# A change to a kernel

A Trainium2 kernel in Tile. Each change is traced through the code before it is run; then its result is given, and at the end why.

## The inputs

From the reference program:

~~~python
kernel_name = 'mk_adj_resnorm_d2_adj_512_b98d68'
def setup_inputs(seed: int = 0):
    np.random.seed(seed)
    _w = jnp.asarray
    def _rec_inputs():
        import jax
        import jax.numpy as jnp
        _gk = jax.random.key(seed)
        x = -0.0002928 + 1 * jax.random.normal(jax.random.fold_in(_gk, 1), (32, 512, 512), jnp.float32)
        _a = jax.random.bernoulli(jax.random.fold_in(_gk, 2), 0.0625, (512, 512))
        _a = jnp.logical_or(_a, jnp.swapaxes(_a, -1, -2))
        _a = jnp.logical_or(_a, jnp.eye(512, dtype=bool))
        _af = _a.astype(jnp.float32)
        adj = _af
        return x, adj
    x, adj = _rec_inputs()
    def _L0_gnn_setup():
        import jax, jax.numpy as jnp
        import numpy as np
        B, N, D = (4, 2048, 512)
        H, HD = (8, 64)
        key = jax.random.key(seed)
        ks = jax.random.split(key, 6)
        x = jax.random.normal(ks[0], (B, N, D), dtype=jnp.float32)
        adj = (jax.random.uniform(ks[1], (N, N)) < 0.1).astype(jnp.float32)
        adj = jnp.maximum(adj, jnp.eye(N, dtype=jnp.float32))
        s = 0.02
        Wq = jax.random.normal(ks[2], (D, H * HD), dtype=jnp.float32) * s
        Wk = jax.random.normal(ks[3], (D, H * HD), dtype=jnp.float32) * s
        Wv = jax.random.normal(ks[4], (D, H * HD), dtype=jnp.float32) * s
        bq = jnp.zeros((H * HD,), dtype=jnp.float32)
        bk = jnp.zeros((H * HD,), dtype=jnp.float32)
        bv = jnp.zeros((H * HD,), dtype=jnp.float32)
        return {'x': x, 'adj': adj, 'Wq': Wq, 'bq': bq, 'Wk': Wk, 'bk': bk, 'Wv': Wv, 'bv': bv}
    _L0_gnn_all = _L0_gnn_setup()
    _L0_gnn_in = {k: v for k, v in _L0_gnn_all.items() if k in ('Wq', 'bq', 'Wk', 'bk', 'Wv', 'bv', )}
    del _L0_gnn_all
    def _L1_gnn_setup():
        import jax, jax.numpy as jnp
        import numpy as np
        B, N, D, O = (8, 4096, 512, 512)
        key = jax.random.key(seed)
        k1, k2, k3, k4 = jax.random.split(key, 4)
        x = jax.random.normal(k1, (B, N, D), dtype=jnp.float32)
        adj = jax.random.uniform(k2, (N, N), dtype=jnp.float32)
        weight = jax.random.normal(k3, (D, O), dtype=jnp.float32) * 0.02
        bias = jax.random.normal(k4, (O,), dtype=jnp.float32) * 0.02
        return {'x': x, 'adj': adj, 'weight': weight, 'bias': bias}
    _L1_gnn_all = _L1_gnn_setup()
    _L1_gnn_in = {k: v for k, v in _L1_gnn_all.items() if k in ('weight', 'bias', )}
    del _L1_gnn_all
    return {
        "x": x,
        "adj": adj,
        "L0_gnn_Wq": _L0_gnn_in["Wq"],
        "L0_gnn_bq": _L0_gnn_in["bq"],
        "L0_gnn_Wk": _L0_gnn_in["Wk"],
        "L0_gnn_bk": _L0_gnn_in["bk"],
        "L0_gnn_Wv": _L0_gnn_in["Wv"],
        "L0_gnn_bv": _L0_gnn_in["bv"],
        "L1_gnn_weight": _L1_gnn_in["weight"],
        "L1_gnn_bias": _L1_gnn_in["bias"],
    }
~~~

## The kernel

This version passes the check below.

~~~python
from contextlib import ExitStack
import concourse.bass as bass
import concourse.tile as tile
from concourse import mybir
from concourse.masks import make_identity
from concourse._compat import with_exitstack
FP = mybir.dt.float32
FR = mybir.dt.float32r
I32 = mybir.dt.int32
U8 = mybir.dt.uint8
AF = mybir.ActivationFunctionType
ALU = mybir.AluOpType
AX = mybir.AxisListType
EPS = 1e-5
NEG = -1.0e9
P = 128
HD = 64
FACTORS = {1: ("A11", "B11"), 2: ("A12", "B21"), 3: ("S4", "B22"), 4: ("A22", "T4"),
           5: ("S1", "T1"), 6: ("S2", "T2"), 7: ("S3", "T3")}
ORDER = (1, 5, 6, 7, 2, 3, 4)
A_AT = {"A11": 0, "A12": 1, "A21": 2, "S3": 2, "A22": 3, "S1": 4, "S2": 5, "S4": 6}
B_AT = {"B11": 0, "B21": 1, "B12": 2, "T3": 2, "B22": 3, "T1": 4, "T2": 5, "T4": 6}
SQ = 32
XIN = 4
GROUP = 4
BOUND = 1.0e20
def load_row(nc, pool, v, name):
    t = pool.tile([P, v.shape[0]], FP, name=name)
    nc.sync.dma_start(t, bass.AP(tensor=v.tensor, offset=v.offset, ap=[[0, P], [1, v.shape[0]]]))
    return t
def load_col(nc, pool, v, name):
    t = pool.tile([P, v.shape[0] // P], FP, name=name)
    nc.sync.dma_start(t, v.rearrange("(c p) -> p c", p=P))
    return t
def load_weight(pool, w, name, queue):
    t = pool.tile([P, w.shape[0] // P, w.shape[1]], FP, name=name)
    queue.dma_start(t, w.rearrange("(c p) f -> p c f", p=P))
    return t
@with_exitstack
def general_kernel(ctx: ExitStack, tc, x, adj, Wq, bq, Wk, bk, Wv, bv, W1, b1, out):
    nc = tc.nc
    B, N, D = x.shape
    H = Wq.shape[1] // HD
    NB, DB = N // P, D // P
    root = float(HD) ** 0.5
    consts = ctx.enter_context(tc.tile_pool(name="g_consts", bufs=1))
    work = ctx.enter_context(tc.tile_pool(name="g_work", bufs=1))
    psum = ctx.enter_context(tc.tile_pool(name="g_psum", bufs=1, space=bass.MemoryType.PSUM))
    ident = consts.tile([P, P], FP, name="g_ident")
    make_identity(nc, ident)
    eps = consts.tile([P, 1], FP, name="g_eps")
    nc.gpsimd.memset(eps, EPS)
    wq = load_weight(consts, Wq, "g_wq", nc.scalar)
    wk = load_weight(consts, Wk, "g_wk", nc.sync)
    wv = load_weight(consts, Wv, "g_wv", nc.scalar)
    w1 = load_weight(consts, W1, "g_w1", nc.scalar)
    bq_c = load_col(nc, consts, bq, "g_bq")
    bk_c = load_col(nc, consts, bk, "g_bk")
    bv_r = load_row(nc, consts, bv, "g_bv")
    b1_r = load_row(nc, consts, b1, "g_b1")
    adj_s = consts.tile([P, NB, N], FP, name="g_adj")
    nc.sync.dma_start(adj_s, adj.rearrange("(c p) m -> p c m", p=P))
    mask = consts.tile([P, NB, N], FP, name="g_mask")
    nc.vector.tensor_scalar(mask, adj_s, 0.0, NEG * root, op0=ALU.is_equal, op1=ALU.mult)
    def transpose(dst, src):
        for c in range(NB):
            pt = psum.tile([P, NB, P], FP, name="g_pt")
            for m in range(NB):
                nc.tensor.transpose(pt[:, m, :], src[:, c, m * P:(m + 1) * P], ident)
            nc.vector.tensor_copy(dst[:, :, c * P:(c + 1) * P], pt)
    def product(dst, left, right, bias=None, col=None):
        for r in range(NB):
            pm = psum.tile([P, N], FP, name="g_pm")
            for d in range(DB):
                nc.tensor.matmul(pm, left[:, d, r * P:(r + 1) * P], right[:, d, :],
                                 start=(d == 0), stop=(d == DB - 1))
            if bias is not None:
                nc.vector.tensor_add(dst[:, r, :], pm, bias)
            elif col is not None:
                nc.vector.tensor_scalar(dst[:, r, :], pm, col[:, r:r + 1], None, op0=ALU.add)
            else:
                nc.vector.tensor_copy(dst[:, r, :], pm)
    def norm(rows):
        stat = work.tile([P, NB, 2], FP, name="g_stat")
        for c in range(NB):
            st = work.tile([P, nc.vector.BN_STATS_DIM], FP, name="g_bnst")
            nc.vector.bn_stats(st, rows[:, c, :])
            nc.vector.bn_aggr(stat[:, c, :], st)
        rstd = work.tile([P, NB], FP, name="g_rstd")
        nc.scalar.activation(rstd, stat[:, :, 1], AF.Sqrt, bias=eps)
        nc.vector.reciprocal(rstd, rstd)
        for c in range(NB):
            nc.vector.tensor_scalar(rows[:, c, :], rows[:, c, :], stat[:, c, 0:1], rstd[:, c:c + 1],
                                    op0=ALU.subtract, op1=ALU.mult)
    adjT = consts.tile([P, NB, N], FP, name="g_adjT")
    transpose(adjT, adj_s)
    with tc.For_i(0, B, 1) as b:
        rows = work.tile([P, NB, D], FP, name="g_x")
        nc.sync.dma_start(rows, x[bass.ds(b, 1)].rearrange("o (c p) d -> p (o c) d", p=P))
        flip = work.tile([P, NB, N], FP, name="g_flip")
        transpose(flip, rows)
        q = work.tile([P, NB, N], FP, name="g_q")
        k = work.tile([P, NB, N], FP, name="g_k")
        v = work.tile([P, NB, D], FP, name="g_v")
        product(q, wq, flip, col=bq_c)
        product(k, wk, flip, col=bk_c)
        product(v, flip, wv, bias=bv_r)
        for c in range(NB):
            for h in range(H):
                lanes, hp = slice((h % 2) * HD, (h % 2 + 1) * HD), h // 2
                ps = psum.tile([P, N], FP, name="g_ps")
                nc.tensor.matmul(ps, q[lanes, hp, c * P:(c + 1) * P], k[lanes, hp, :], start=True, stop=True)
                neg = work.tile([P, N], FP, name="g_neg")
                nmax = work.tile([P, 1], FP, name="g_nmax")
                total = work.tile([P, 1], FP, name="g_sum")
                nc.vector.tensor_tensor_reduce(neg, ps, mask[:, c, :], scale=-1.0 / root, scalar=3.0e38,
                                               op0=ALU.add, op1=ALU.min, accum_out=nmax)
                e = work.tile([P, 1, N], FP, name="g_e")
                nc.scalar.activation(e[:, 0, :], neg, AF.Exp, bias=nmax, scale=-1.0, accum_out=total)
                pt = psum.tile([P, NB, P], FP, name="g_pt")
                for j in range(NB):
                    nc.tensor.transpose(pt[:, j, :], e[:, 0, j * P:(j + 1) * P], ident)
                et = work.tile([P, NB, P], FP, name="g_et")
                nc.vector.tensor_copy(et, pt)
                po = psum.tile([P, HD], FP, name="g_po")
                for j in range(NB):
                    nc.tensor.matmul(po, et[:, j, :], v[:, j, h * HD:(h + 1) * HD],
                                     start=(j == 0), stop=(j == NB - 1))
                nc.vector.reciprocal(total, total)
                att = work.tile([P, HD], FP, name="g_att")
                nc.vector.tensor_scalar(att, po, total, None, op0=ALU.mult)
                row = rows[:, c, h * HD:(h + 1) * HD]
                nc.vector.tensor_add(row, row, att)
        norm(rows)
        y = work.tile([P, NB, N], FP, name="g_flip")
        product(y, rows, adjT)
        for c in range(NB):
            nc.vector.tensor_add(rows[:, c, :], rows[:, c, :], b1_r)
        z = work.tile([P, NB, D], FP, name="g_v")
        product(z, y, w1)
        nc.vector.tensor_add(rows, rows, z)
        norm(rows)
        nc.sync.dma_start(out[bass.ds(b, 1)].rearrange("o (c p) d -> p (o c) d", p=P), rows)
def gnn_resnorm_kernel(tc, *args):
    nc = tc.nc
    with tc.tile_pool(name="verdict", bufs=1) as keep:
        verdict = keep.tile([1, 1], I32, name="verdict")
        fast_kernel(tc, verdict, *args)
        amiss = nc.values_load(verdict[0:1, 0:1], min_val=0, max_val=1,
                               skip_runtime_bounds_check_because="it is a comparison's result, 0 or 1")
        with tc.If(amiss > 0):
            general_kernel(tc, *args)
@with_exitstack
def fast_kernel(ctx: ExitStack, tc, verdict, x, adj, Wq, bq, Wk, bk, Wv, bv, W1, b1, out):
    nc = tc.nc
    B, N, D = x.shape
    H = Wq.shape[1] // HD
    HP = H // 2
    NB = N // P
    DB = D // P
    assert N == 512 and D == 512 and H * HD == D
    root = float(HD) ** 0.5
    consts = ctx.enter_context(tc.tile_pool(name="consts", bufs=1))
    work = ctx.enter_context(tc.tile_pool(name="work", bufs=2))
    psum = ctx.enter_context(tc.tile_pool(name="psum", bufs=1, space=bass.MemoryType.PSUM))
    ctx.enter_context(tc.manual_schedule())
    def bank(*shape):
        return psum.tile([P, *shape], FP, name="bank", tag="bank", bufs=8)
    X, IN = {}, {}
    half = N // 2
    def load(b):
        X[b] = work.tile([P, NB, D], FP, name="xT" if b == B - 1 > 1 else "xs", bufs=1 if b == B - 1 > 1 else 2)
        nc.sync.dma_start(X[b], x[b].rearrange("(c p) d -> p c d", p=P))
    def load_blocks(b):
        for c in range(NB):
            IN[b, c] = work.tile([P, D], FP, name="xin", bufs=XIN)
            nc.sync.dma_start(IN[b, c], x[b, c * P:(c + 1) * P, :])
    def load_squares(b):
        for d in range(DB):
            IN[b, d] = work.tile([P, N // SQ, SQ], FP, name="xin", bufs=XIN)
            for i in range(P // SQ):
                cols = x[b, :, d * P + i * SQ:d * P + (i + 1) * SQ]
                nc.sync.dma_start(IN[b, d][i * SQ:(i + 1) * SQ, :, :], cols.rearrange("(j r) f -> r j f", r=SQ))
    def load_factors(w, name):
        t = consts.tile([P, 7, 2, half], FP, name=name)
        for s in range(2):
            nc.sync.dma_start(t[:, 2 * s:2 * s + 2, :, :].rearrange("p a c f -> p (a c) f"),
                              w[:, s * half:(s + 1) * half].rearrange("(c p) f -> p c f", p=P))
        return t
    load_blocks(0)
    wq = load_factors(Wq, "wq")
    bq_c = load_col(nc, consts, bq, "bq_c")
    wk = load_factors(Wk, "wk")
    bk_c = load_col(nc, consts, bk, "bk_c")
    adj_s = work.tile([P, NB, N], FP, name="yT", bufs=1)
    nc.sync.dma_start(adj_s, adj.rearrange("(c p) m -> p c m", p=P))
    wv = load_factors(Wv, "wv")
    bv_r = load_row(nc, consts, bv, "bv_r")
    if B > 1:
        load_squares(1)
    load(0)
    w1 = load_factors(W1, "w1")
    b1_r = load_row(nc, consts, b1, "b1_r")
    if B > 1:
        load(1)
    ident = consts.tile([P, P], FP, name="ident")
    make_identity(nc, ident)
    ones = consts.tile([P, P // GROUP], FP, name="ones")
    nc.gpsimd.memset(ones, 1.0)
    eps = consts.tile([P, 1], FP, name="eps")
    nc.gpsimd.memset(eps, EPS)
    sums = consts.tile([P, B * (H // GROUP)], FP, name="sums")
    inverses = consts.tile([P, NB, GROUP], FP, name="inverses")
    nc.gpsimd.memset(inverses, 0.0)
    adjT = consts.tile([P, NB, N], FR, name="adjT")
    inexact = consts.tile([P, NB], FP, name="inexact")
    gap = consts.tile([P, NB, N], U8, name="gap")
    def adjacency(c):
        pt = bank(NB, P)
        for m in range(NB):
            nc.tensor.transpose(pt[:, m, :], adj_s[:, c, m * P:(m + 1) * P], ident)
        block = adjT[:, :, c * P:(c + 1) * P]
        nc.vector.tensor_copy(block, pt)
        cut = work.tile([P, NB, P], FP, name="attT")
        nc.vector.tensor_tensor(cut, pt, block.bitcast(FP), op=ALU.not_equal)
        nc.vector.tensor_reduce(inexact[:, c:c + 1], cut, axis=AX.XY, op=ALU.add)
        nc.vector.tensor_scalar(gap[:, :, c * P:(c + 1) * P], pt, 0.0, None, op0=ALU.is_equal)
    XT, QT, KT, V = {}, {}, {}, {}
    def sum_weights(w, n):
        b11, b21, b12, b22, t1, t2, t4 = (w[:, i, :, :] for i in range(7))
        nc.vector.tensor_sub(*((t1, b12, b11), (b12, b22, b12), (t2, b22, t1), (t4, b21, t2))[n])
    def combine(w, bias):
        for n in range(4):
            sum_weights(w, n)
        width = bias.shape[1] // 2
        nc.vector.tensor_sub(bias[:, width:], bias[:, width:], bias[:, :width])
    def combine_rows(t):
        a11, a12, a21, _, s1, s2, s4 = (t[:, i, :, :] for i in range(7))
        nc.gpsimd.tensor_sub(s2, s1, a11)
        nc.gpsimd.tensor_sub(a21, a11, a21)
        nc.gpsimd.tensor_sub(s4, a12, s2)
    def x_transpose(b, c):
        if c == 0:
            XT[b] = work.tile([P, 7, 2, half], FP, name="xT", bufs=1)
        xt = XT[b]
        pt = bank(2, 2, P)
        for d in range(DB):
            nc.tensor.transpose(pt[:, d // 2, d % 2, :], IN[b, c][:, d * P:(d + 1) * P], ident)
        below, cols = c // 2, slice(c % 2 * P, (c % 2 + 1) * P)
        nc.scalar.activation(xt[:, 2 * below:2 * below + 2, :, cols], pt, AF.Copy)
        if below:
            nc.vector.tensor_add(xt[:, A_AT["S1"], :, cols], pt[:, 1, :, :], xt[:, A_AT["A21"], :, cols])
    def turn_squares(b, d):
        if d == 0:
            XT[b] = work.tile([P, 7, 2, half], FP, name="yT" if b == 1 else "xT", bufs=1)
        xt = XT[b]
        nc.vector.transpose(xt[:, d // 2:d // 2 + 3:2, d % 2, :],
                            IN[b, d].rearrange("p j f -> p (j f)").rearrange("p (a n) -> p a n", a=2))
    def sum_rows(b):
        xt = XT[b]
        if b:
            nc.gpsimd.tensor_add(xt[:, A_AT["S1"], :, :], xt[:, A_AT["A21"], :, :], xt[:, A_AT["A22"], :, :])
        combine_rows(xt)
    def block_product(pm, t, w, i, turned=False):
        left, right = FACTORS[i]
        left, right = t[:, A_AT[left], :, :], w[:, B_AT[right], :, :]
        if turned:
            left, right = right, left
        for r in range(2):
            for d in range(2):
                nc.tensor.matmul(pm[:, r, :], left[:, d, r * P:(r + 1) * P], right[:, d, :],
                                 start=(d == 0), stop=(d == 1))
    def project(b, which, i):
        w, bias, store = {"q": (wq, bq_c, QT), "k": (wk, bk_c, KT), "v": (wv, bv_r, V)}[which]
        values = which == "v"
        if i == 1:
            store[b] = [work.tile([P, NB, half] if values else [P, 2, N], FP, name=which, bufs=3 if values else 2) for _ in range(2)]
        if values:
            c11, c12 = (t[:, 0:2, :] for t in store[b])
            c21, c22 = (t[:, 2:4, :] for t in store[b])
        else:
            c11, c12 = (t[:, :, 0:half] for t in store[b])
            c21, c22 = (t[:, :, half:] for t in store[b])
        pm = bank(2, half)
        block_product(pm, XT[b], w, i, turned=not values)
        add = nc.vector.tensor_add
        if i in (1, 5):
            out_, s = (c11, 0) if i == 1 else (c22, 1)
            if values:
                add(out_, pm, bias[:, None, s * half:(s + 1) * half].to_broadcast([P, 2, half]))
            else:
                for r in range(2):
                    nc.scalar.activation(out_[:, r, :], pm[:, r, :], AF.Identity,
                                         bias=bias[:, 2 * s + r:2 * s + r + 1])
        elif i == 6:
            add(c12, pm, c11)
        elif i == 7:
            add(c21, pm, c12)
            nc.gpsimd.tensor_add(c12, c12, c22)
            nc.gpsimd.tensor_add(c22, c22, c21)
        else:
            into = {2: c11, 3: c12, 4: c21}[i]
            add(into, pm, into)
    def flips(b):
        return [(turn_squares if b else x_transpose, b, c) for c in range(NB)] + [(sum_rows, b)] if b < B else []
    def projections(b):
        if b >= B:
            return []
        units = [(project, b, which, i) for which in "qkv" for i in ORDER]
        for n in (5, 12):
            units[n:n + 4] = units[n + 2:n + 4] + units[n:n + 2]
        return units
    STAT, RSTD, SHIFT, HIGH, LOW = {}, {}, {}, {}, {}
    def statistics(b, which, c):
        if b + which not in STAT:
            STAT[b + which] = work.tile([P, 2 * NB, 2], FP, name="stat", bufs=3)
            RSTD[b + which] = work.tile([P, 2 * NB], FP, name="rstd", bufs=3)
            SHIFT[b + which] = work.tile([P, 2 * NB], FP, name="shift", bufs=3)
        st = work.tile([P, nc.vector.BN_STATS_DIM], FP, name="bnst")
        nc.vector.bn_stats(st, X[b][:, c, :])
        nc.vector.bn_aggr(STAT[b + which][:, which * NB + c, :], st)
    def square_root(t, slots):
        nc.scalar.activation(RSTD[t][:, slots], STAT[t][:, slots, 1], AF.Sqrt, bias=eps)
    def invert_root(t, slots):
        rstd = RSTD[t][:, slots]
        nc.vector.reciprocal(rstd, rstd)
        nc.vector.scalar_tensor_tensor(SHIFT[t][:, slots], STAT[t][:, slots, 0], -1.0, rstd,
                                       op0=ALU.mult, op1=ALU.mult)
    def normalise(t, slot):
        row = X[t - slot // NB][:, slot % NB, :]
        nc.scalar.activation(row, row, AF.Identity, bias=SHIFT[t][:, slot:slot + 1],
                             scale=RSTD[t][:, slot:slot + 1])
    def split(b, d):
        high = HIGH[b, d] = work.tile([P, NB, P], FR, name="high")
        low = LOW[b, d] = work.tile([P, NB, P], FR, name="low")
        cols = X[b][:, :, d * P:(d + 1) * P]
        nc.scalar.activation(high, cols, AF.Copy)
        nc.vector.tensor_sub(low, cols, high.bitcast(FP))
        nc.gpsimd.tensor_add(cols, cols, b1_r[:, None, d * P:(d + 1) * P].to_broadcast([P, NB, P]))
    def store(b, blocks=None):
        for c in blocks or ():
            nc.sync.dma_start(out[b, c * P:(c + 1) * P, :], X[b][:, c, :])
        if blocks is None:
            nc.sync.dma_start(out[b].rearrange("(c p) d -> p c d", p=P), X[b])
    def turn_over(b):
        store(b - 2)
        if b < B - 1:
            load(b)
    YT, MIX = {}, {}
    def aggregate(b, d):
        if d == 0:
            YT[b] = work.tile([P, 7, 2, half], FP, name="yT", bufs=1)
        yt = YT[b]
        pm = bank(2, half)
        parts = [part[:, m, :] for part in (LOW.pop((b, d)), HIGH.pop((b, d))) for m in range(NB)]
        for n, part in enumerate(parts):
            nc.tensor.matmul(pm.rearrange("p a n -> p (a n)"), part, adjT[:, n % NB, :],
                             start=(n == 0), stop=(n == 2 * NB - 1))
        nc.scalar.activation(yt[:, d // 2:d // 2 + 3:2, d % 2, :], pm, AF.Copy)
        if d >= 2:
            nc.vector.tensor_add(yt[:, A_AT["S1"], d % 2, :], pm[:, 1, :], yt[:, A_AT["A21"], d % 2, :])
        if d == DB - 1:
            combine_rows(yt)
    def split_rows(b, c):
        high = HIGH[b, c] = work.tile([P, D], FR, name="high")
        low = LOW[b, c] = work.tile([P, D], FR, name="low")
        row = X[b][:, c, :]
        nc.scalar.activation(high, row, AF.Copy)
        nc.vector.tensor_sub(low, row, high.bitcast(FP))
    def add_bias(b, c):
        nc.gpsimd.tensor_add(X[b][:, c, :], X[b][:, c, :], b1_r)
    def aggregate_rows(b):
        yt = YT[b] = work.tile([P, 7, 2, half], FP, name="yT", bufs=1)
        banks = [bank(2, half) for _ in range(DB)]
        for c in range(NB):
            for d, pm in enumerate(banks):
                for part in (LOW[b, c], HIGH[b, c]):
                    nc.tensor.matmul(pm.rearrange("p a n -> p (a n)"), part[:, d * P:(d + 1) * P], adjT[:, c, :],
                                     start=(c == 0 and part is LOW[b, c]), stop=(c == NB - 1 and part is HIGH[b, c]))
        for d, pm in enumerate(banks):
            block = yt[:, d // 2:d // 2 + 3:2, d % 2, :]
            if d % 2:
                nc.vector.tensor_copy(block, pm)
            else:
                nc.scalar.activation(block, pm, AF.Copy)
            if d >= 2:
                nc.vector.tensor_add(yt[:, A_AT["S1"], d % 2, :], pm[:, 1, :], yt[:, A_AT["A21"], d % 2, :])
        combine_rows(yt)
    def convolve(b, i):
        pm = bank(2, half)
        block_product(pm, YT[b], w1, i)
        x11, x12, x21, x22 = (X[b][:, 2 * r:2 * r + 2, s * half:(s + 1) * half] for r in range(2) for s in range(2))
        if i == 1:
            MIX[b] = work.tile([P, 2, half], FP, name="mix", tag="low")
            nc.scalar.activation(MIX[b], pm, AF.Copy)
        if i in (6, 7):
            nc.vector.tensor_add(MIX[b], pm, MIX[b])
            for block in (x12,) if i == 6 else (x21, x22):
                nc.gpsimd.tensor_add(block, block, MIX[b])
        for block in {1: (x11,), 5: (x12, x22), 2: (x11,), 3: (x12,), 4: (x21,)}.get(i, ()):
            nc.vector.tensor_add(block, pm, block)
    def aggregation(b):
        return [[(f, b, d) for d in range(DB)] if b >= 0 else [] for f in (split, aggregate)]
    def convolution(b):
        return [(convolve, b, i) for i in (1, 2, 5, 6, 7, 3, 4)] if b >= 0 else []
    E, ES, AT, TOTAL, INVERSE = {}, {}, {}, {}, {}
    PAIRS = GROUP // 2
    def scores(b, g):
        later = []
        for hp in range(g * PAIRS, (g + 1) * PAIRS):
            for j in range(NB):
                e = E[b, hp, j] = work.tile([P, 2, N], FP, name="e", bufs=8)
                ps = [bank(N) for _ in range(2)]
                for s in range(2):
                    lanes = slice(s * HD, (s + 1) * HD)
                    keys, queries = KT[b][hp // 2][lanes, hp % 2, :], QT[b][hp // 2][lanes, hp % 2, :]
                    nc.tensor.matmul(ps[s], keys[:, j * P:(j + 1) * P], queries, start=True, stop=True)
                for s in range(2):
                    nc.vector.scalar_tensor_tensor(e[:, s, :], gap[:, j, :], NEG * root, ps[s],
                                                   op0=ALU.mult, op1=ALU.add)
                nc.scalar.activation(e, e, AF.Exp, scale=1.0 / root)
            added = [(add_exponentials, b, hp, j) for j in range(1, NB)]
            if hp % PAIRS:
                later = added
            else:
                run(added)
        return later
    def add_exponentials(b, hp, j):
        if j == 1:
            ES[b, hp] = work.tile([P, 2, N], FP, name="es", bufs=PAIRS)
        nc.gpsimd.tensor_add(ES[b, hp], ES[b, hp] if j > 1 else E[b, hp, 0], E[b, hp, j])
    def attend(b, hp):
        po = bank(N)
        for j in range(NB):
            e = E.pop((b, hp, j))
            for s in range(2):
                h = 2 * (hp % 2) + s
                values = V[b][hp // 2][:, j, h * HD:(h + 1) * HD]
                nc.tensor.matmul(po[s * HD:(s + 1) * HD, :], values, e[:, s, :],
                                 start=(j == 0), stop=(j == NB - 1))
        AT[b, hp] = work.tile([P, N], FP, name="attT")
        nc.scalar.activation(AT[b, hp], po, AF.Copy)
    def add_up(b, g):
        width = P // GROUP
        pm = bank(N)
        for h in range(GROUP):
            es = ES[b, (g * GROUP + h) // 2][:, h % 2, :]
            nc.tensor.matmul(pm[h * width:(h + 1) * width, :], ones, es, start=True, stop=True,
                             tile_position=(0, h * width))
        for hp in range(g * PAIRS, (g + 1) * PAIRS):
            ES.pop((b, hp))
        total = TOTAL[b, g] = work.tile([P, N], FP, name="total", bufs=1)
        at = b * (H // GROUP) + g
        nc.scalar.activation(total, pm, AF.Copy, accum_out=sums[:, at:at + 1])
    def invert(b, g):
        total = TOTAL.pop((b, g))
        pt = bank(NB, GROUP, P // GROUP)
        for c in range(NB):
            nc.tensor.transpose(pt[:, c, :, :], total[:, c * P:(c + 1) * P], ident)
        inverse = INVERSE[b, g] = work.tile([P, NB, GROUP], FP, name="inverse")
        nc.vector.reciprocal(inverse, pt[:, :, :, 0])
        nc.gpsimd.tensor_add(inverses, inverses, inverse)
    def residual(b, hp):
        at = AT.pop((b, hp))
        pt = bank(NB, 2, HD)
        for c in range(NB):
            nc.tensor.transpose(pt[:, c, :, :], at[:, c * P:(c + 1) * P], ident)
        first = 2 * hp % GROUP
        inverse = INVERSE[b, 2 * hp // GROUP][:, :, first:first + 2]
        nc.vector.tensor_mul(pt, pt, inverse[:, :, :, None].to_broadcast([P, NB, 2, HD]))
        cols = X[b][:, :, hp * P:(hp + 1) * P]
        nc.vector.tensor_add(cols, pt.rearrange("p c s d -> p c (s d)"), cols)
        if hp == HP - 1 and b < B - 1:
            for c in range(NB):
                statistics(b, 0, c)
    def judge():
        seen = consts.tile([P, 3], FP, name="seen")
        nc.vector.tensor_reduce(seen[:, 0:1], sums, axis=AX.X, op=ALU.add)
        nc.vector.tensor_reduce(seen[:, 1:2], inverses, axis=AX.XY, op=ALU.add)
        nc.vector.tensor_reduce(seen[:, 2:3], inexact, axis=AX.X, op=ALU.add)
        well = consts.tile([P, 3], FP, name="well")
        nc.vector.tensor_scalar(well[:, 0:2], seen[:, 0:2], BOUND, None, op0=ALU.is_le)
        nc.vector.tensor_scalar(well[:, 2:3], seen[:, 2:3], 0.0, None, op0=ALU.is_equal)
        nc.vector.tensor_mul(well[:, 0:1], well[:, 0:1], well[:, 1:2])
        nc.vector.tensor_mul(well[:, 0:1], well[:, 0:1], well[:, 2:3])
        return well[:, 0:1]
    def run(units):
        for unit in units:
            unit[0](*unit[1:])
    run(flips(0))
    combine(wq, bq_c)
    first = projections(0)
    run(first[:5])
    combine(wk, bk_c)
    run(first[5:9])
    combine(wv, bv_r)
    for c in range(NB):
        adjacency(c)
        run(first[9 + c:10 + c])
    run(first[13:17] + flips(1)[:NB] + first[17:] + flips(1)[NB:])
    def norm(t, which):
        if t - which < 0:
            return []
        lo, hi = which * NB, (which + 1) * NB
        return [(square_root, t, slice(lo, hi)), (invert_root, t, slice(lo, hi))] + [
            (normalise, t, slot) for slot in range(lo, hi)]
    def survey(b):
        return [(statistics, b, 1, c) for c in range(NB)] if b >= 0 else []
    def weighed(units):
        weight = {project: 0.5, aggregate: 0.55, x_transpose: 0.13, convolve: 0.5}
        return [(u, weight.get(u[0], 0.0)) for u in units]
    def units_of(b):
        made, turned = projections(b + 1), flips(b + 2)
        splits, gathered = aggregation(b - 1)
        young, old, seen = norm(b - 1, 0), norm(b - 1, 1), survey(b - 2)
        ready = [(turn_over, b)] if b > 1 else []
        if b == B - 1:
            older = convolution(b - 2)
            units = young[:2]
            for k in range(4):
                units += older[k:k + 1] + young[k + 2:k + 3]
            units += older[4:5] + splits[:1] + older[5:6] + splits[1:2] + older[6:]
            for d in range(DB):
                units += gathered[d:d + 1] + splits[d + 2:d + 3]
            units = weighed(units + seen + old + ready)
            return units, [sum(w for _, w in units)] * 2
        if old:
            both = [[(f, b - 1, slice(0, 2 * NB))] for f in (square_root, invert_root)]
            behind = [seen[:2], seen[2:]] + both + [old[2:4], old[4:] + ready] + [[u] for u in young[2:]]
        else:
            behind = [ready] + [[u] for u in young]
        if b == 0:
            behind = [[]] + [[(sum_weights, w1, n)] for n in range(4)]
        behind += [[] for _ in range(11 - len(behind))] + [splits[:1], [], splits[1:2]]
        units = []
        for k, unit in enumerate(made[:16]):
            units += [unit] + (behind[k] if k < len(behind) else [])
        first = sum(w for _, w in weighed(units))
        values = made[16:]
        units += values[:3] + gathered[:1] + splits[2:3] + gathered[1:2] + values[3:] + splits[3:]
        if b == B - 2 > 0:
            units += [(load, B - 1)]
        units += gathered[2:3] + turned[:1] + gathered[3:]
        convolved = convolution(b - 1) if b < B - 2 else []
        for k in range(7):
            units += convolved[k:k + 1] + turned[k + 1:k + 2]
        units = weighed(units)
        return units, [first, sum(w for _, w in units)]
    GROUPS = H // GROUP
    groups = [(b, g) for b in range(B) for g in range(GROUPS)]
    later = scores(*groups[0])
    for i, (b, g) in enumerate(groups):
        if g == 0:
            units, ends = units_of(b)
            done = 0.0
        def release():
            run(later)
            later.clear()
        def work_until(part):
            nonlocal done
            begin = ends[g - 1] if g else 0.0
            while units and (units[0][1] == 0 or done < begin + (ends[g] - begin) * part - 0.3):
                unit, w = units.pop(0)
                run([unit])
                done += w
                if unit[0] == project and unit[3] == 7:
                    release()
        if i == 0:
            release()
        for hp in range(g * PAIRS, (g + 1) * PAIRS):
            attend(b, hp)
        add_up(b, g)
        if i == len(groups) - 1:
            break
        later = scores(*groups[i + 1])
        if g == 0 and b + 2 < B:
            load_squares(b + 2)
        work_until(0.35)
        invert(b, g)
        work_until(0.6 if g else 0.85)
        for hp in range(g * PAIRS, (g + 1) * PAIRS):
            residual(b, hp)
        work_until(1.0)
        if g == GROUPS - 1:
            run([u for u, _ in units])
        release()
    t = B - 1
    rest, last = convolution(t - 1), convolution(t)
    run(rest[:1])
    invert(t, GROUPS - 1)
    for hp in range(HP - PAIRS, HP):
        residual(t, hp)
    run(rest[1:2])
    for c in range(NB):
        statistics(t, 0, c)
    ahead = norm(t, 0)
    run(ahead[:1] + rest[2:3] + ahead[1:2])
    for c in range(NB):
        run(ahead[2 + c:3 + c] + rest[3 + c:4 + c])
        split_rows(t, c)
    run(rest[3 + NB:])
    aggregate_rows(t)
    for c in range(NB):
        add_bias(t, c)
    halves = {}
    def half_statistics(c, s):
        if c not in halves:
            halves[c] = work.tile([P, 2, nc.vector.BN_STATS_DIM], FP, name="halves", bufs=NB)
        nc.vector.bn_stats(halves[c][:, s, :], X[t][:, c, s * half:(s + 1) * half])
    seen, old = survey(t - 1), norm(t, 1)
    beside = {1: seen[:2], 2: seen[2:], 5: old[:2], 6: old[2:4], 7: old[4:]}
    for unit in last:
        run([unit] + beside.get(unit[2], []))
        if unit[2] == 6:
            well = judge()
        if unit[2] == 7 and t > 0:
            store(t - 1)
        for c, s in {2: ((0, 0), (1, 0)), 3: ((0, 1), (1, 1), (2, 1), (3, 1)), 4: ((2, 0), (3, 0))}.get(unit[2], ()):
            half_statistics(c, s)
            if (c < 2) == (s == 1):
                if t + 1 not in STAT:
                    for table, name, shape in ((STAT, "stat", (2 * NB, 2)), (RSTD, "rstd", (2 * NB,)),
                                               (SHIFT, "shift", (2 * NB,))):
                        table[t + 1] = work.tile([P, *shape], FP, name=name, bufs=3)
                nc.vector.bn_aggr(STAT[t + 1][:, NB + c, :], halves[c])
        ready = {3: (0, 1), 4: (2, 3)}.get(unit[2], ())
        if ready:
            slots = slice(NB + ready[0], NB + ready[1] + 1)
            square_root(t + 1, slots)
            invert_root(t + 1, slots)
            for c in ready:
                normalise(t + 1, NB + c)
                store(t, [c])
    pm = bank(N)
    nc.tensor.matmul(pm[0:1, 0:1], well, ones[:, 0:1], start=True, stop=True)
    nc.vector.tensor_scalar(verdict, pm[0:1, 0:1], P - 0.5, None, op0=ALU.is_lt)
_INS = ["x", "adj", "L0_gnn_Wq", "L0_gnn_bq", "L0_gnn_Wk", "L0_gnn_bk", "L0_gnn_Wv", "L0_gnn_bv",
        "L1_gnn_weight", "L1_gnn_bias"]
def kernel(**inputs):
    import numpy as np
    import concourse.bacc as bacc
    from concourse.bass_utils import run_bass_kernel_spmd
    nc = bacc.Bacc("TRN2", target_bir_lowering=False, num_devices=1)
    arrays, args = {}, []
    for name in _INS:
        a = np.ascontiguousarray(inputs[name])
        arrays[f"in_{name}_dram"] = a
        args.append(nc.dram_tensor(f"in_{name}_dram", a.shape, mybir.dt.from_np(a.dtype), kind="ExternalInput").ap())
    shape = arrays["in_x_dram"].shape
    args.append(nc.dram_tensor("out_dram", shape, FP, kind="ExternalOutput").ap())
    with tile.TileContext(nc) as tc:
        gnn_resnorm_kernel(tc, *args)
    r = run_bass_kernel_spmd(nc, [arrays], core_ids=[0])
    return r.results[0]["out_dram"]
~~~

## The check

Each version is built for the chip and then run in the instruction-level simulator with its race detector on. The run must end, and the outputs must be finite and agree with the reference within bounds. A version can fail by a data race, a semaphore race, a deadlock, NaN or inf, wrong values, a read of memory that it has not written, or a refusal by the build. The simulator fills memory that was never written with NaN and refuses most reads of bytes that still belong to an earlier tile. Tile gives a tile its slot at its first write; tiles of one tag take their slots in the order in which the code first writes them, while other ready work may be reordered; a deadlock over slots is found when the kernel is built.

## Change 1, to the kernel above

~~~diff
--- before.py
+++ after.py
@@ -331,8 +331,13 @@
         nc.scalar.activation(row, row, AF.Identity, bias=SHIFT[t][:, slot:slot + 1],
                              scale=RSTD[t][:, slot:slot + 1])
     def split(b, d):
-        high = HIGH[b, d] = work.tile([P, NB, P], FR, name="high")
-        low = LOW[b, d] = work.tile([P, NB, P], FR, name="low")
+        if b == B - 2 and d > 1:
+            both = work.tile([P, 2, NB, P], FR, name="k", bufs=2)
+            high, low = both[:, 0, :, :], both[:, 1, :, :]
+        else:
+            high = work.tile([P, NB, P], FR, name="high")
+            low = work.tile([P, NB, P], FR, name="low")
+        HIGH[b, d], LOW[b, d] = high, low
         cols = X[b][:, :, d * P:(d + 1) * P]
         nc.scalar.activation(high, cols, AF.Copy)
         nc.vector.tensor_sub(low, cols, high.bitcast(FP))
@@ -344,8 +349,7 @@
             nc.sync.dma_start(out[b].rearrange("(c p) d -> p c d", p=P), X[b])
     def turn_over(b):
         store(b - 2)
-        if b < B - 1:
-            load(b)
+        load(b)
     YT, MIX = {}, {}
     def aggregate(b, d):
         if d == 0:
@@ -368,7 +372,7 @@
         nc.scalar.activation(high, row, AF.Copy)
         nc.vector.tensor_sub(low, row, high.bitcast(FP))
     def add_bias(b, c):
-        nc.gpsimd.tensor_add(X[b][:, c, :], X[b][:, c, :], b1_r)
+        nc.vector.tensor_add(X[b][:, c, :], X[b][:, c, :], b1_r)
     def aggregate_rows(b):
         yt = YT[b] = work.tile([P, 7, 2, half], FP, name="yT", bufs=1)
         banks = [bank(2, half) for _ in range(DB)]
@@ -391,11 +395,11 @@
         block_product(pm, YT[b], w1, i)
         x11, x12, x21, x22 = (X[b][:, 2 * r:2 * r + 2, s * half:(s + 1) * half] for r in range(2) for s in range(2))
         if i == 1:
-            MIX[b] = work.tile([P, 2, half], FP, name="mix", tag="low")
+            MIX[b] = work.tile([P, 2, half], FP, name="mix", tag="q" if b >= B - 3 else "low", bufs=2)
             nc.scalar.activation(MIX[b], pm, AF.Copy)
         if i in (6, 7):
             nc.vector.tensor_add(MIX[b], pm, MIX[b])
-            for block in (x12,) if i == 6 else (x21, x22):
+            for block in (x12,) if i == 6 else (x22, x21):
                 nc.gpsimd.tensor_add(block, block, MIX[b])
         for block in {1: (x11,), 5: (x12, x22), 2: (x11,), 3: (x12,), 4: (x21,)}.get(i, ()):
             nc.vector.tensor_add(block, pm, block)
@@ -497,7 +501,9 @@
     for c in range(NB):
         adjacency(c)
         run(first[9 + c:10 + c])
-    run(first[13:17] + flips(1)[:NB] + first[17:] + flips(1)[NB:])
+    run(first[13:16])
+    later = scores(0, 0)
+    run(first[16:17] + flips(1)[:NB] + first[17:] + flips(1)[NB:] + later)
     def norm(t, which):
         if t - which < 0:
             return []
@@ -512,17 +518,11 @@
     def units_of(b):
         made, turned = projections(b + 1), flips(b + 2)
         splits, gathered = aggregation(b - 1)
-        young, old, seen = norm(b - 1, 0), norm(b - 1, 1), survey(b - 2)
-        ready = [(turn_over, b)] if b > 1 else []
+        young, old, seen = norm(b - 1, 0) if b < B - 1 else [], norm(b - 1, 1), survey(b - 2)
+        ready = [(turn_over, b)] if 1 < b < B - 1 else []
         if b == B - 1:
             older = convolution(b - 2)
-            units = young[:2]
-            for k in range(4):
-                units += older[k:k + 1] + young[k + 2:k + 3]
-            units += older[4:5] + splits[:1] + older[5:6] + splits[1:2] + older[6:]
-            for d in range(DB):
-                units += gathered[d:d + 1] + splits[d + 2:d + 3]
-            units = weighed(units + seen + old + ready)
+            units = weighed(older[:3] + splits[3:] + older[3:] + gathered + seen)
             return units, [sum(w for _, w in units)] * 2
         if old:
             both = [[(f, b - 1, slice(0, 2 * NB))] for f in (square_root, invert_root)]
@@ -548,7 +548,6 @@
         return units, [first, sum(w for _, w in units)]
     GROUPS = H // GROUP
     groups = [(b, g) for b in range(B) for g in range(GROUPS)]
-    later = scores(*groups[0])
     for i, (b, g) in enumerate(groups):
         if g == 0:
             units, ends = units_of(b)
@@ -563,10 +562,9 @@
                 unit, w = units.pop(0)
                 run([unit])
                 done += w
-                if unit[0] == project and unit[3] == 7:
-                    release()
-        if i == 0:
-            release()
+                if unit[0] == (project if b < B - 1 else convolve):
+                    if b == B - 1 or unit[3] == 7:
+                        release()
         for hp in range(g * PAIRS, (g + 1) * PAIRS):
             attend(b, hp)
         add_up(b, g)
@@ -577,12 +575,14 @@
             load_squares(b + 2)
         work_until(0.35)
         invert(b, g)
-        work_until(0.6 if g else 0.85)
+        work_until((0.6 if b != B - 2 else 1.0) if g else 0.85)
         for hp in range(g * PAIRS, (g + 1) * PAIRS):
             residual(b, hp)
         work_until(1.0)
         if g == GROUPS - 1:
             run([u for u, _ in units])
+            if b == B - 2:
+                run(norm(b, 0) + aggregation(b)[0][:3])
         release()
     t = B - 1
     rest, last = convolution(t - 1), convolution(t)
@@ -590,7 +590,10 @@
     invert(t, GROUPS - 1)
     for hp in range(HP - PAIRS, HP):
         residual(t, hp)
-    run(rest[1:2])
+    old, seen = norm(t - 1, 1), survey(t - 1)
+    run(old[:1] + rest[1:2] + old[1:])
+    if t > 1:
+        store(t - 2)
     for c in range(NB):
         statistics(t, 0, c)
     ahead = norm(t, 0)
@@ -599,23 +602,24 @@
         run(ahead[2 + c:3 + c] + rest[3 + c:4 + c])
         split_rows(t, c)
     run(rest[3 + NB:])
-    aggregate_rows(t)
     for c in range(NB):
         add_bias(t, c)
+    run(seen[:2])
+    aggregate_rows(t)
     halves = {}
     def half_statistics(c, s):
         if c not in halves:
             halves[c] = work.tile([P, 2, nc.vector.BN_STATS_DIM], FP, name="halves", bufs=NB)
         nc.vector.bn_stats(halves[c][:, s, :], X[t][:, c, s * half:(s + 1) * half])
-    seen, old = survey(t - 1), norm(t, 1)
-    beside = {1: seen[:2], 2: seen[2:], 5: old[:2], 6: old[2:4], 7: old[4:]}
+    old = norm(t, 1)
+    beside = {1: seen[2:], 2: old[:2], 5: old[2:3], 6: old[3:5], 7: old[5:]}
     for unit in last:
         run([unit] + beside.get(unit[2], []))
-        if unit[2] == 6:
+        if unit[2] == 2:
             well = judge()
         if unit[2] == 7 and t > 0:
             store(t - 1)
-        for c, s in {2: ((0, 0), (1, 0)), 3: ((0, 1), (1, 1), (2, 1), (3, 1)), 4: ((2, 0), (3, 0))}.get(unit[2], ()):
+        for c, s in {2: ((0, 0), (1, 0)), 3: ((2, 1), (3, 1), (0, 1), (1, 1)), 4: ((2, 0), (3, 0))}.get(unit[2], ()):
             half_statistics(c, s)
             if (c < 2) == (s == 1):
                 if t + 1 not in STAT:
~~~

### Trace

1. The hunks in order. B=32, NB=DB=4, H=8, GROUP=4, PAIRS=2, half=256.
- `split`: for b=30, d=2 and 3, high and low become halves of one `[P,2,NB,P]` tile under tag "k".
- `turn_over`: always loads.
- `add_bias`: moves from gpsimd to vector.
- `convolve`: MIX goes to tag "q" for b>=29; the x21/x22 order is swapped.
- Prologue: `scores(0, 0)` moves between `first[13:16]` and `first[16:17]`, and its later list runs there.
- `units_of`: batch 31's list loses young, old, ready and splits 0 to 2.
- Main loop: the first `scores` and the `i == 0` release go; release also follows `convolve` at b=31; at b=30, g=1 all work precedes residual; norm(30,0) and three splits end b=30.
- Epilogue: norm(30,1) and store(29) are added; add_bias and two surveys precede `aggregate_rows`; judge and beside move; half-statistics are reordered.

2. Does early `scores(0, 0)` read finished q and k? The swaps at n=5 and n=12 give q1 q5 q6 q7 q2 k1 k5 q3 q4 k6 k7 k2 v1 v5 k3 k4 v6, and so on. `first[9 + c]` runs indices 9 to 12, and `first[13:16]` is v5, k3, k4. All q and k units are thus written, and `gap` is complete after the four `adjacency` calls. `scores` needs E, ES, `run` and PAIRS; `run` is defined just above. V is read only by `attend`, after `first[17:]`.

3. Is the later list run twice? `run(... + later)` does not clear it, so add_exponentials(0,1,1..3) remain in it. At i=0 the loop calls attend and add_up, then `later = scores(*groups[i + 1])` replaces the list before any `work_until` can call `release`. No second run occurs. ES[0,1] exists before `add_up(0,0)`, and "e" receives exactly 8 tiles for its 8 buffers.

4. Tag "k", bytes: `both` is 2*4*128*4 = 4096 per partition, and KT's `[P,2,N]` is 2*512*4 = 4096. There is no growth. KT[31][0] serves hp 0 and 1, KT[31][1] serves hp 2 and 3. scores(31,0) is issued in iteration (30,1), before its `work_until`. split(30,2) comes at that iteration's end and takes KT[31][0]'s slot, whose reads have all been issued. split(30,3) is in batch 31's units; scores(31,1) is issued before `work_until(0.35)`, so KT[31][1]'s readers also precede it. A wait on those matmuls points backwards only.

5. Are the slices legal operands? `block.bitcast(FP)` in `adjacency` already takes a bitcast of a slice, the same form as `high.bitcast(FP)` here. `part[:, m, :]` of a `[P,NB,P]` slice is `[P,P]`. High is written through ACT into FR and low through DVE into FR before aggregate reads either. The two writes cover disjoint halves, and each half is wholly written.

6. Tag "q": MIX is 2048 bytes in a 4096-byte slot. MIX[29] starts in `older[:1]` of batch 31, after scores(31,1) has been issued, so QT[31] has no reader still to come. MIX[30] takes the second slot, and MIX[31] takes MIX[29]'s, finished at convolve(29,7). Staying under "low" would have collided: LOW[30,0] and LOW[30,1] fill both low slots until aggregate(30). The tag change avoids that.

7. Batch 31's units: convolve(29) 1,2,5; split(30,3); convolve(29) 6,7,3,4; aggregate(30,0..3); survey(29). YT[30] reuses the single yT slot after YT[29]'s last read. The weight is 7*0.5+4*0.55 = 5.7. At part 1.0 the loop stops at 5.4; after three aggregates done is 5.15, so the fourth runs, and the zero-weight surveys follow. Nothing is left for (31,1), which breaks before the flush. The first convolve releases add_exponentials(31,3,·), so ES[31,3] exists for add_up(31,1).

8. norm(30,0) ends b=30. `residual(30,3)` ran statistics(30,0,c) just before it, filling STAT[30] slots 0 to 3. survey(29) fills slots 4 to 7 in batch 31, and `old = norm(t - 1, 1)` reads exactly those. store(29) follows that norm, replacing the dropped turn_over(31). turn_over still runs for 2..30, and load(31) stays in batch 30's units, after XT[31]'s projections.

9. Could the move of `aggregate_rows` close a cycle? Tags high and low have 2 buffers against four `split_rows`, so c=2's ACT copy waits for aggregate_rows's c=0 matmuls. DVE then holds at low c=2, with convolve(30,4)'s add, low c=3, four add_bias and two surveys behind it. PE needs convolve(30,4)'s bank plus four for aggregate_rows: five of 8. Earlier banks are drained by DVE work ahead of low c=2. The c=0 matmuls read only HIGH/LOW[31,0] and adjT, none of which waits on add_bias or a survey. PE advances, slots free, and DVE resumes.

10. add_bias on vector: all SBUF fp32 operands. It must follow both reads of the row by `split_rows`; its code position is later and Tile tracks that write-after-read between ACT and DVE. Convolve(31) adds afterwards. Two SBUF inputs of one VectorE operation should start in the same quadrant, the Trainium skill says; X[31] and b1_r both start at partition 0.

11. Epilogue statistics. seen[:2] comes after all seven rest units; seen[2:] beside i=1; old (norm(31,1), batch 30) starts beside i=2, so STAT[31] slots 4 to 7 are complete. Slices 2, 1, 2, 1 cover its six units, and store(30) follows the last. "stat" has 3 buffers; STAT[32] takes STAT[29]'s, long finished.

12. judge at i=2 reads sums, inverses and inexact. add_up(31,1) and invert(31,1) precede it; `well` is still made once. Half-statistics at i=3: x22 is finished by 5 and 7, and x12 by 3. The aggregate condition fires for c<2 at s=1, after their s=0 halves from i=2. x21 waits for i=4, as before. Swapping x22 and x21 changes only which of two disjoint blocks is added first.

13. Weighing: no fault has emerged. The riskiest new access is split(30,2)/(30,3) reusing K's slots while batch 31's scores are pending; `later = scores(*groups[i + 1])` ahead of both splits closes it. The next risk is step 9's wait, closed by the bank count. The manual scheduler's inner ordering is not printed, which leaves some doubt. The expectation is a pass.

Verdict before the run: it passes the check (chance of passing: 86 in 100).

### Result

The version passed the check. It also gave the right result on a Trainium2 chip.

## Why change 1 passed

A near version deadlocked:

~~~text
DeadlockException: Deadlock detected!
Tile yT_18081 (needed by I-18091, InstActivation from kernel.py::358) is waiting for a slot of tag 'yT' (without tag= or offset=, a tile's tag is its name) of pool 'work' (bufs=1); all of that tag's slots are held by yT_17850.
If the tiles on a line above must be live at the same time, raise bufs= for their tag or give some of them another tag.
  line 653, in kernel: with tile.TileContext(nc) as tc:
~~~

From that version to this one:

~~~diff
--- before.py
+++ after.py
@@ -332,6 +332,11 @@
                              scale=RSTD[t][:, slot:slot + 1])
     def split(b, d):
-        high = HIGH[b, d] = work.tile([P, NB, P], FR, name="high")
-        low = LOW[b, d] = work.tile([P, NB, P], FR, name="low")
+        if b == B - 2 and d > 1:
+            both = work.tile([P, 2, NB, P], FR, name="k", bufs=2)
+            high, low = both[:, 0, :, :], both[:, 1, :, :]
+        else:
+            high = work.tile([P, NB, P], FR, name="high")
+            low = work.tile([P, NB, P], FR, name="low")
+        HIGH[b, d], LOW[b, d] = high, low
         cols = X[b][:, :, d * P:(d + 1) * P]
         nc.scalar.activation(high, cols, AF.Copy)
@@ -391,5 +396,5 @@
         x11, x12, x21, x22 = (X[b][:, 2 * r:2 * r + 2, s * half:(s + 1) * half] for r in range(2) for s in range(2))
         if i == 1:
-            MIX[b] = work.tile([P, 2, half], FP, name="mix", tag="low")
+            MIX[b] = work.tile([P, 2, half], FP, name="mix", tag="q" if b >= B - 3 else "low", bufs=2)
             nc.scalar.activation(MIX[b], pm, AF.Copy)
         if i in (6, 7):
@@ -518,8 +523,5 @@
         if b == B - 1:
             older = convolution(b - 2)
-            units = older[:2]
-            for d in range(DB):
-                units += gathered[d:d + 1] + splits[d + 2:d + 3] + older[d + 2:d + 3]
-            units = weighed(units + older[DB + 2:] + seen + ready)
+            units = weighed(older[:3] + splits[3:] + older[3:] + gathered + seen)
             return units, [sum(w for _, w in units)] * 2
         if old:
@@ -581,5 +583,5 @@
             run([u for u, _ in units])
             if b == B - 2:
-                run(norm(b, 0) + aggregation(b)[0][:2])
+                run(norm(b, 0) + aggregation(b)[0][:3])
         release()
     t = B - 1
~~~

The change breaks most easily at tag "yT", which has `bufs=1`. `aggregate(30, 0)` makes `YT[30]`, and its first write is the ScalarE Copy into `yt`. That write needs the slot of `YT[29]`, which `convolve(29, i)` reads through `block_product(pm, YT[b], w1, i)` for all seven i.

The line that keeps it right is `units = weighed(older[:3] + splits[3:] + older[3:] + gathered + seen)`. Every part of `older` comes before `gathered`, so the wait of `YT[30]` points only at earlier code.

The near version ran `older[:2]`, then `gathered[d:d + 1] + splits[d + 2:d + 3] + older[d + 2:d + 3]` for each d. There `aggregate(30, 0)` follows only convolve(29) 1 and 2, and products 5, 6, 7, 3 and 4, which still read `YT[29]`, come later.

The message fits: an `InstActivation`, I-18091, needs yT_18081 while yT_17850 holds the only slot. The message gives no batch, but counting back from the hunk that starts at line 391, line 358 of the near version is the Copy in `aggregate`. Only at b=30 does that Copy come, in code order, before reads of the older `YT`, so the two tiles are `YT[30]` and `YT[29]`.

The rule that the code's `bufs=1` and the message support is narrow: a tile's first write that precedes, in code order, the last read of the tile whose slot it needs waits on later code, and is safe only if that code can run without it. Step 9's `split_rows` waits on `aggregate_rows` in this way and passes. In the near version `aggregate(30, 2)` reads `HIGH[30, 2]`, whose ScalarE copy is written after the held Copy, and convolve(29) 7, 3 and 4 come after that aggregate.

The trace in hindsight. Step 7 decided it: it lists convolve(29) 1, 2, 5, 6, 7, 3, 4 ahead of the aggregates and says "YT[30] reuses the single yT slot after YT[29]'s last read".

Recounted: 7*0.5 + 4*0.55 = 5.7, the threshold is 5.4, and three aggregates reach 5.15.

Step 13 named the slots of "k" as the riskiest access; the near version's run shows "yT" to be a place that did break.

The pass settles the doubt about the manual scheduler's inner ordering for this build, and step 9's possible cycle. Step 13 alone names the unprinted scheduler behaviour, on which step 9 leans too. The chip's right result is a separate observation.

To carry over. When units of two batches are interleaved around a tag with `bufs=1` under a manual schedule, list every read of the older tile and check that all of them come, in code order, before the younger tile's first write.
